# A change to a kernel

A Trainium2 kernel in raw Bass for eight cores. Each change is traced through the code before it is run; then its result is given, and at the end why.

## The inputs

From the reference program:

~~~python
kernel_name = 'mk_macaron_d1_jaxref_1024_1448ea'
def setup_inputs(seed: int = 0):
    np.random.seed(seed)
    _w = jnp.asarray
    def _L0_attn_setup():
        import jax, jax.numpy as jnp
        import numpy as np
        DIM = 1024
        DIM_HEAD = 128
        HEADS = 8
        DIM_INNER = DIM_HEAD * HEADS
        key = jax.random.key(seed)
        k_x, k_qkv, k_out = jax.random.split(key, 3)
        x = jax.random.normal(k_x, (2, 2048, DIM), dtype=jnp.float32)
        gamma = jnp.ones((DIM,), dtype=jnp.float32)
        w_qkv = jax.random.uniform(k_qkv, (DIM_INNER * 3, DIM), dtype=jnp.float32, minval=-1.0, maxval=1.0) / np.sqrt(DIM)
        w_out = jax.random.uniform(k_out, (DIM, DIM_INNER), dtype=jnp.float32, minval=-1.0, maxval=1.0) / np.sqrt(DIM_INNER)
        return {'x': x, 'gamma': gamma, 'w_qkv': w_qkv, 'w_out': w_out}
    _L0_attn_in = _L0_attn_setup()
    def _L0_ffn_setup():
        import jax, jax.numpy as jnp
        import numpy as np
        LORA_DIM = 16
        LORA_TOKEN_INDEX = 1
        B, S, D, H = (4, 2048, 1024, 4096)
        key = jax.random.key(seed)
        ks = jax.random.split(key, 6)
        x = jax.random.normal(ks[0], (B, S, D), dtype=jnp.float32)
        W1 = jax.random.normal(ks[1], (H, D), dtype=jnp.float32) * 0.02
        b1 = jnp.zeros((H,), dtype=jnp.float32)
        W2 = jax.random.normal(ks[2], (D, H), dtype=jnp.float32) * 0.02
        b2 = jnp.zeros((D,), dtype=jnp.float32)
        scale = jnp.asarray(0.001, dtype=jnp.float32)
        return {'x': x, 'W1': W1, 'b1': b1, 'W2': W2, 'b2': b2, 'scale': scale}
    _L0_ffn_in = _L0_ffn_setup()
    _d = {
        "L0_attn_x": _L0_attn_in["x"],
        "L0_attn_gamma": _L0_attn_in["gamma"],
        "L0_attn_w_qkv": _L0_attn_in["w_qkv"],
        "L0_attn_w_out": _L0_attn_in["w_out"],
        "L0_ffn_W1": _L0_ffn_in["W1"],
        "L0_ffn_b1": _L0_ffn_in["b1"],
        "L0_ffn_W2": _L0_ffn_in["W2"],
        "L0_ffn_b2": _L0_ffn_in["b2"],
        "L0_ffn_scale": _L0_ffn_in["scale"],
    }
    _x0 = _d["L0_attn_x"]
    _d["L0_attn_x"] = jax.random.normal(jax.random.fold_in(jax.random.key(seed), 1), (16, 2048, 1024), dtype=_x0.dtype)
    del _x0
    return _d
~~~

## The kernel

This version passes the check below. Parts that the changes do not touch are left out, as marked.

~~~python
import contextlib
import numpy as np
import ml_dtypes
import concourse.bass as bass
import concourse.mybir as mybir
F32 = mybir.dt.float32
BF16 = mybir.dt.bfloat16
AF = mybir.ActivationFunctionType
ALU = mybir.AluOpType
AX = mybir.AxisListType
bfnp = ml_dtypes.bfloat16
DM = 1024
S = 2048
BPC = 2
H = 4096
CC = 8
HC = 32
DH = 128
HEADS = 8
NHALF = 2
HPH = 4
SCALE_ATTN = DH ** -0.5
CUSH = 30.0
NT = 1024
LN_EPS = 1e-5
QO0, K0, V0 = 0, 5 * S, 8 * S
NSLAB = 24
SLABW = 4096
SM_B1, SM_GAM, SM_B2, SM_SCALE, SM_W = 0, HC, HC + CC, HC + 2 * CC, HC + 2 * CC + 1
def host_constants():
    c = {}
    c["ident_bf"] = np.eye(128, dtype=bfnp)
    j = np.arange(128)[None, :]
    k = np.arange(128)[:, None]
    c["tri_bf"] = np.where(j >= k, 1.0, 0.0).astype(bfnp)
    mask = np.zeros((128, 4), np.float32)
    for i in range(4):
        mask[32 * i, i] = 1.0
    c["mask_f32"] = mask
    return c
class Sig:
    def __init__(self, sem, step, known):
        self.sem, self.step, self.known = sem, step, known
        self.seen, self.n = {}, 0
    def up(self, key):
        self.n += self.step
        self.seen[key] = self.n
        return self.step
    def at(self, key):
        return self.known[key] if self.known is not None else 1
COMPUTE_SIGS = (
    "sum_mm", "sq_mm", "tr_mm", "even_mm", "h_mm", "w2_mm", "proj_mm", "nrm_mm", "s_mm", "rs_mm", "pv_mm", "op_mm",
    "sq", "musq", "lnv", "rstd", "lt_ev", "odd", "gelu", "w2_ev", "proj_ev", "proj_evd", "nsq", "bnd_mm", "nmask", "nln", "nsqrt", "exp", "b2h",
    "add", "var", "sub", "xnd", "res", "nmax", "nprod", "nneg", "recip", "hi", "lo", "comb", "take", "oaev", "mask", "tsub", "tok", "lq_ev", "addp", "ope", "resp", "resa", "wbt",
    "cst", "warm", "mcopy", "subp", "xnp", "sqa", "shi", "slo",
)
DMA_SIGS = ("ini", "late", "xp0", "xp1", "xp2", "xp3", "xr0", "xr1", "xr2", "xr3", "evw", "evq", "ev0", "ev1", "xs2", "fl0", "fl1", "wc0", "wc1", "wc2", "last") + tuple(
    f"xl{i}" for i in range(8)) + tuple(f"st{i}" for i in range(8))
def fresh(st, seq, ti):
    return ti == 0 and not (st == "f1" and seq > 0)
def quads(st, seq, ti):
    if fresh(st, seq, ti):
        return [(0, 0), (1, 0), (0, 1), (1, 1)] + [(q, nh) for q in range(2, 8) for nh in range(2)]
    return [(q, nh) for q in range(8) for nh in range(2)]
def chunk_steps(st, seq, ti, q, nh):
    if fresh(st, seq, ti) and q == 0 and (st == "f1" or nh == 1):
        return [(0, 1), (1, 2), (2, 3), (3, 4), (4, 5), (5, 6), (6, 8)]
    if fresh(st, seq, ti) and q == 1 and nh == 0:
        return [(0, 4), (4, 8)]
    return [(0, 8)]
def cold(st, seq, n0):
    return st == "f1" and seq == 0 and n0 < NT
def applied_by_pool(st, seq, n0, cc):
    return cold(st, seq, n0) and 4 <= cc < 7
def next_norms(st, seq, ti):
    if ti == 0:
        return (st, seq, NT), (st, seq, NT + 512)
    if st == "f1":
        return ("at", seq, 0), ("at", seq, 512)
    if seq + 1 < BPC:
        return ("f1", seq + 1, 0), ("f1", seq + 1, 512)
    return None
def weight_uses():
    out = []
    for seq in range(BPC):
        for st in ("f1", "at", "f2"):
            if st == "at":
                for hh, n in [(hh, n) for hh in range(NHALF) for n in (2, 0, 1)] + [(0, 3), (1, 3)]:
                    out.append((("at", seq, hh, n), 16 + hh * 4 + n))
                continue
            for ti in range(2):
                for q in range(8):
                    out.append((("w1", st, seq, ti, q), q))
                for oc in range(8):
                    out.append((("w2", st, seq, ti, oc), 8 + oc))
    return out
USES = weight_uses()
USE_NO = {name: n for n, (name, _) in enumerate(USES)}
FEED = [n for n, (name, _) in enumerate(USES) if name[0] != "at"]
AHEAD = 3
UNITS = [(h, qb) for h in range(HEADS) for qb in range(4)]
def even_on_pe(n):
    kind, st, seq, ti, j = USES[n][0]
    return kind == "w1" and fresh(st, seq, ti) and j < 2
def even_bank(n):
    kind, st, seq, ti, j = USES[n][0]
    return ((5, 4) if st == "f1" else (4, 6))[j]
FIRST = [("v", 0, t) for t in range(8)]
FIRST += [(kind, h, nb) for kind in "qk" for h in range(2) for nb in range(2)]
FIRST += [("q", 0, 2), ("k", 0, 2), ("q", 1, 2), ("k", 1, 2)] + [("v", 0, t) for t in range(8, 12)]
FIRST += [("q", 0, 3), ("k", 0, 3)] + [("v", 0, t) for t in range(12, 16)]
LATER = [("q", 1, 3), ("k", 1, 3)]
LATER += [(kind, h, nb) for kind, h in (("q", 2), ("k", 2), ("q", 3), ("k", 3), ("q", 4), ("k", 4)) for nb in range(4)]
LATER += [("v", 1, t) for t in range(16)]
PART0 = [("p0", qb, oc) for qb in (2, 3) for oc in range(CC)]
for _h in range(5, HEADS):
    LATER += [(kind, _h, nb) for kind in "qk" for nb in range(4)]
    LATER += [PART0.pop(0) for _ in range((4, 4, 2)[_h - 5])]
LATER += PART0
HALVES = [(6, 6, 6, 6)] + [(6, 4, 5, 5)] * 5 + [(6, 5, 5, 2), (3, 3, 8, 8)]
TAIL = [(qb, oc) for oc in range(CC) for qb in (1, 2)] + [(3, oc) for oc in range(CC)]
def tail_on_pool(qb, oc):
    return qb == 2 or (qb == 3 and oc % 2 == 1)
def gathered(qb):
    return qb >= 2
class Order:
    def __init__(self):
        self.items, self.now, self.due, self.open, self.norm_at = [], 0.0, [], False, 0.0
    def settle(self):
        later, held = [], False
        for t, item in sorted(self.due, key=lambda d: d[0]):
            if t <= self.now and not (self.open and item[0] in ("norm", "bound")) and not (held and item[0] == "sq"):
                self.items.append(item)
            else:
                held = held or item[0] == "norm"
                later.append((t, item))
        self.due = later
    def hurry(self, ui):
        self.items += [item for t, item in sorted(self.due, key=lambda d: d[0])
                       if item[0] in ("comb", "tail") and item[3] == ui]
        self.due = [d for d in self.due if not (d[1][0] in ("comb", "tail") and d[1][3] == ui)]
    def add(self, item, time):
        self.items.append(item)
        self.now += time
        self.settle()
    def after(self, time, item):
        self.due.append((self.now + time, item))
# ... lines 148 to 170 left out
        for half in range(2):
# ... lines 172 to 209 left out
SCHED = attn_order()
S_BANK = (0, 1, 2)
SUM_OF = {i[4]: (i[5], i[3] // 4) for i in SCHED if i[0] == "pv"}
LAST_G = {i[5]: i[4] for i in SCHED if i[0] == "pv"}
LAST_OF = {}
# ... lines 215 to 217 left out
LAST_PROJ = [i[1:4] for i in SCHED if i[0] == "proj"][-1]
def emit(tables):
    nc = bass.Bass("TRN2", target_bir_lowering=False)
    C = host_constants()
    xT = nc.dram_tensor("xT", [BPC, CC, 128, S], F32, kind="ExternalInput").ap()
    outT = nc.dram_tensor("outT", [BPC, CC, 128, S], F32, kind="ExternalOutput").ap()
    wall = nc.dram_tensor("wall", [NSLAB, 128, SLABW], F32, kind="ExternalInput").ap()
    smallh = nc.dram_tensor("smallh", [128, SM_W], F32, kind="ExternalInput").ap()
    evd = nc.dram_tensor("evd", [2, 2, 16, DM], BF16, kind="Internal").ap()
    consts = {k: nc.inline_tensor(v, name=k).ap() for k, v in C.items()}
    with contextlib.ExitStack() as ctx:
        def sb(name, shape, dtype):
            return ctx.enter_context(nc.sbuf_tensor(name, shape, dtype))
        R = sb("R", [128, CC * S], F32)
        arena = sb("arena", [128, HC * NT], BF16)
        xn = sb("xn", [128, CC * S], BF16)
# ... lines 234 to 260 left out
        F = [xn[:, 8192 + 4096 * i: 12288 + 4096 * i].bitcast(F32) for i in range(2)]
# ... lines 262 to 265 left out
        ps = [ctx.enter_context(nc.psum_tensor(f"ps{i}", [128, 512], F32)) for i in range(8)]
# ... lines 267 to 269 left out
        for name in COMPUTE_SIGS:
            g[name] = Sig(ctx.enter_context(nc.semaphore(name=name)), 1, tables.get(name))
        for name in DMA_SIGS:
            g[name] = Sig(ctx.enter_context(nc.semaphore(name=name)), 16, tables.get(name))
        def rsl(cc, t0, w=512):
            return R[:, cc * S + t0: cc * S + t0 + w]
        def xsl(st, cc, n0, w=512):
            slot = (n0 // 512) if st == "at" else (n0 // 512) % 2
            c0 = slot * 4096 + cc * 512 + n0 % 512
            return xn[:, c0:c0 + w]
        def h_act(hc, nh):
            return arena[:, hc * NT + nh * 512: hc * NT + (nh + 1) * 512]
# ... lines 282 to 298 left out
        def evicted(e, seq, kind, h, nb):
            name = evicter(kind, h)
            e.wait_ge(g[name].sem, g[name].at((seq, kind, h, nb)))
        def evicter(kind, h):
            return "proj_evd" if h >= (1 if kind == "v" else 2) else "proj_ev"
        def qcol(h, nb):
            return (QO0 + h * S if h < 5 else V0 + (h - 5) * S) + nb * 512
        def kcol(h, t0):
            return K0 + (h % 3) * S + t0
        def vcol(hh, kt):
            return V0 + hh * 4 * S + kt * 512
        def ln_places(st, n0):
            if (st, n0) == ("f2", 0):
                return rstd, tA, ps[7], 6, 7
            if (st, n0) == ("f2", 512):
                return tC, tC, tC, 7, 5
            if n0 % NT == 0:
                return tB, tA, rstd, 6, 7
            return tC, tC, tC, 5, 4 if (st, n0) == ("at", 1536) else 7
        def four_squares(st, seq, n0):
            return n0 < NT and st != "at" and fresh(st, seq, 0)
        def sq_place(st, seq, n0, cc):
            if four_squares(st, seq, n0):
                return xn[:, 4096 + (cc % 4) * 512: 4608 + (cc % 4) * 512]
            return sqt[:, (cc % 2) * 512:(cc % 2 + 1) * 512]
        def pooled(st, seq, n0):
            return not (n0 < NT and st != "at" and fresh(st, seq, 0))
        def split_mean(st, seq, n0):
            return pooled(st, seq, n0) and not (st == "at" and n0 >= NT)
        def square_sum(st, n0):
            return evt[3] if (st, n0) == ("at", 1536) else evt[2]
        def pool_sum(st, seq, n0):
            return (st == "f2" and n0 < NT) or (cold(st, seq, n0) and n0 > 0)
        def even_place(n):
            return ps[even_bank(n)] if even_on_pe(n) else ev[n % 2]
        def lt_place(st, seq):
            return xn[0:16, 6144:7168] if fresh(st, seq, 0) else sqt[0:16, :]
        def odd_at(st, seq):
            return oddc[(2 * seq + (st == "f2")) % 2]
# ... lines 338 to 351 left out
        def attn_slab(e, name):
            n = USE_NO[name]
            e.wait_ge(g[f"wc{n % 3}"].sem, g[f"wc{n % 3}"].at(n))
            return wb[n % 3]
        def tensor_program(pe):
            freed = {}
            def bank_free(b):
                if b in freed:
                    name, key = freed[b]
                    pe.wait_ge(g[name].sem, g[name].at(key))
            def ln_mean(st, seq, n0):
                k = (st, seq, n0)
                src, _, _, b, _ = ln_places(st, n0)
                bank_free(b)
                if pool_sum(st, seq, n0):
                    pe.wait_ge(g["addp"].sem, g["addp"].at((k, 6)))
                elif split_mean(st, seq, n0):
                    pe.wait_ge(g["shi"].sem, g["shi"].at(k))
                    pe.wait_ge(g["slo"].sem, g["slo"].at(k))
                    pe.matmul(ps[b][:, :], meanb[:, :], shi, start=True, stop=False)
                    pe.matmul(ps[b][:, :], meanb[:, :], slo, start=False, stop=True).then_inc(
                        g["sum_mm"].sem, g["sum_mm"].up(k))
                    freed[b] = ("sub", (k, CC - 1))
                    return
                else:
                    pe.wait_ge(g["add"].sem, g["add"].at((k, 6)))
                pe.matmul(ps[b][:, :], meanf[:, :], src[:, :], start=True, stop=True).then_inc(
                    g["sum_mm"].sem, g["sum_mm"].up(k))
                freed[b] = ("sub", (k, CC - 1))
            def ln_square(st, seq, n0, cc):
                k = (st, seq, n0)
                b = ln_places(st, n0)[4]
                if cc == 0:
                    bank_free(b)
                pe.wait_ge(g["sq"].sem, g["sq"].at((k, cc)))
                pe.matmul(ps[b][:, :], meanb[:, :], sq_place(st, seq, n0, cc), start=(cc == 0), stop=(cc == CC - 1)).then_inc(g["sq_mm"].sem, g["sq_mm"].up((k, cc)))
                freed[b] = ("xnd", (st, seq, n0, CC - 1)) if (st, n0) == ("f2", 0) else ("var", k)
            def ln_four(st, seq, n0, half):
                k = (st, seq, n0)
                b = ln_places(st, n0)[4]
                if half == 0:
                    bank_free(b)
                pe.wait_ge(g["sqa"].sem, g["sqa"].at((k, 4 * half + 3)))
                pe.matmul(ps[b][:, :], meanb[:, :], sqt[:, 512:1024], start=(half == 0), stop=(half == 1)).then_inc(
                    g["sq_mm"].sem, g["sq_mm"].up((k, 4 * half + 3)))
                freed[b] = ("var", k)
            def turn_tokens(st, seq):
                pe.wait_ge(g["tok"].sem, g["tok"].at((st, seq)))
                bank_free(token_bank[st])
                for cc in range(CC):
                    i = pe.transpose(token_rows[st][:, cc * 128:(cc + 1) * 128], tk[:, cc * 16:(cc + 1) * 16], ident[:, :])
                i.then_inc(g["tr_mm"].sem, g["tr_mm"].up((st, seq)))
                freed[token_bank[st]] = ("lq_ev", (st, seq))
            def even_row(n):
                _, st, seq, ti, j = USES[n][0]
                pe.wait_ge(g["lt_ev"].sem, g["lt_ev"].at((st, seq)))
                bank_free(even_bank(n))
                pe.matmul(ps[even_bank(n)][:, :], ident[0:16, 0:1].broadcast_to([16, 128]),
                          lt_place(st, seq)[:, j * 512:(j + 1) * 512], start=True, stop=True).then_inc(g["even_mm"].sem, g["even_mm"].up(n))
                freed[even_bank(n)] = ("wbt", (n, 1))
            def w2_side(st, seq, ti, n, t):
                norms = next_norms(st, seq, ti)
                if norms is None:
                    return
                a, b = norms
                for k, n1 in ((a, 2), (b, 7)):
                    if n == n1 and t == 1:
                        ln_four(*k, 0)
                    if n == n1 + 1 and t == 3:
                        ln_four(*k, 1)
                if st == "f1" and ti == 1:
                    for n0, half in {(11, 1): ((1024, 0),), (13, 0): ((1536, 0),), (15, 2): ((1024, 1),)}.get((n, t), ()):
                        ln_four("at", seq, n0, half)
                    if n == 15 and t == 1:
                        ln_mean("at", seq, 1024)
                if n == 3 and t == 1:
                    ln_mean(*a)
                if n == 5 and t == 1:
                    ln_mean(*b)
                if n == 11 and t == 1 and a[0] == "f1" and a[2] == 0:
                    turn_tokens("f1", a[1])
            def ffn(st, seq):
                f = (st, seq)
                for ti in range(2):
                    t0 = ti * NT
                    base = USE_NO[("w1", st, seq, ti, 0)]
                    for n, (q, nh) in enumerate(quads(st, seq, ti)):
                        use = base + q
                        wt = wb[use % 3]
                        n0 = t0 + nh * 512
                        steps = chunk_steps(st, seq, ti, q, nh)
                        if len(steps) == 1:
                            pe.wait_ge(g["xnd"].sem, g["xnd"].at((st, seq, n0, CC - 1)))
                        for c0, c1 in steps:
                            for i in range(4):
                                if c0 == 0:
                                    bank_free(i)
                                for cc in range(c0, c1):
                                    if i == 0 and cc % 4 == 0:
                                        pe.wait_ge(g["wbt"].sem, g["wbt"].at((use, cc // 4)))
                                    if i == 0 and len(steps) > 1:
                                        done = g["xnp" if applied_by_pool(st, seq, n0, cc) else "xnd"]
                                        pe.wait_ge(done.sem, done.at((st, seq, n0, cc)))
                                    m = pe.matmul(ps[i][:, :], wt[:, cc * 512 + i * 128: cc * 512 + (i + 1) * 128],
                                                  xsl(st, cc, n0), start=(cc == 0), stop=(cc == CC - 1))
                                if c1 == CC:
                                    m.then_inc(g["h_mm"].sem, g["h_mm"].up((f, ti, q, nh, i)))
                                    freed[i] = ("gelu", (f, ti, q, nh, i))
                            if cold(st, seq, n0) and n == 0:
                                for cc in {1: (4, 5), 2: (6, 7)}.get(c0, ()):
                                    ln_square(st, seq, 512, cc)
                                if c0 == 4:
                                    ln_mean(st, seq, 512)
                    for n in range(16):
                        oc, nh = n // 2, n % 2
                        use = USE_NO[("w2", st, seq, ti, oc)]
                        wt = wb[use % 3]
                        b = n % 4
                        bank_free(b)
                        pe.wait_ge(g["gelu"].sem, g["gelu"].at((f, ti, 7, nh, 3)))
                        for k in range(HC):
                            if k % 16 == 0:
                                pe.wait_ge(g["wbt"].sem, g["wbt"].at((use, k // 16)))
                            m = pe.matmul(ps[b][:, :], wt[:, k * 128:(k + 1) * 128], h_act(k // 4 + 8 * (k % 4), nh),
                                          start=(k == 0), stop=(k == HC - 1))
                            if k % 8 == 7:
                                if k == HC - 1:
                                    m.then_inc(g["w2_mm"].sem, g["w2_mm"].up((f, ti, oc, nh)))
                                w2_side(st, seq, ti, n, k // 8)
                        freed[b] = ("w2_ev", (f, ti, oc, nh))
            def warm(count):
                for _ in range(count):
                    pe.matmul(ps[0][:, :], meanb[:, :], shi, start=True, stop=True)
            def start():
                for cc in range(CC):
                    ln_square("f1", 0, 0, cc)
                ln_mean("f1", 0, 0)
                warm(16)
                pe.wait_ge(g["ini"].sem, g["ini"].at("all"))
                turn_tokens("f1", 0)
                warm(3)
                even_row(0)
                even_row(1)
                for cc in range(4):
                    ln_square("f1", 0, 512, cc)
                warm(6)
            def attn(seq):
                wo = {}
                def out_projection(qb, oc, b, f0, f1, first, last):
                    if oc == 0:
                        pe.wait_ge(g["oaev"].sem, g["oaev"].at((seq, (12 if f1 == HPH else 28) + qb)))
                    for f8 in range(f0, f1):
                        hh, fc = f8 // HPH, f8 % HPH
                        if hh not in wo:
                            wo[hh] = attn_slab(pe, ("at", seq, hh, 3))
                        o0 = qcol(f8, qb)
                        m = pe.matmul(ps[b][:, :], wo[hh][:, fc * 1024 + oc * 128: fc * 1024 + (oc + 1) * 128],
                                      arena[:, o0:o0 + 512], start=(first and f8 == f0), stop=(last and f8 == f1 - 1))
                    if last and f1 == HPH:
                        m.then_inc(g["op_mm"].sem, g["op_mm"].up((seq, "p0", qb, oc)))
                        freed[b] = ("resa", (seq, "p0", qb, oc))
                    elif last:
                        m.then_inc(g["op_mm"].sem, g["op_mm"].up((seq, qb, oc)))
                        freed[b] = ("ope" if tail_on_pool(qb, oc) else "resa", (seq, qb, oc))
                pe.wait_ge(g["late"].sem, g["late"].at("all"))
                turn, scoring, groups = 0, False, 0
                for item in SCHED:
                    what = item[0]
                    if what in ("proj", "op", "p0", "norm", "bound"):
                        rot = (6, 7) if scoring else (0, 1, 2)
                        b = rot[turn % len(rot)]
                    if what == "proj":
                        _, kind, h, nb, half = item
                        if half == 0:
                            if groups == 3:
                                ln_four("at", seq, 1536, 1)
                                ln_mean("at", seq, 1536)
                            groups += 1
                            bank_free(b)
                            wt = attn_slab(pe, ("at", seq, h // (1 if kind == "v" else 4), "qkv".index(kind)))
                            pe.wait_ge(g["xnd"].sem,
                                       g["xnd"].at(("at", seq, (nb // 4 if kind == "v" else nb) * 512, CC - 1)))
                        for cc in range(4 * half, 4 * half + 4):
                            if kind == "v":
                                m = pe.matmul(ps[b][:, :], xsl("at", cc, nb * 128, 128),
                                              wt[:, cc * 512:(cc + 1) * 512], start=(cc == 0), stop=(cc == CC - 1))
                            else:
                                c0 = cc * 512 + (h % 4) * 128
                                m = pe.matmul(ps[b][:, :], wt[:, c0:c0 + 128], xsl("at", cc, nb * 512),
                                              start=(cc == 0), stop=(cc == CC - 1))
                        if half == 1:
                            m.then_inc(g["proj_mm"].sem, g["proj_mm"].up((seq, kind, h, nb)))
                            freed[b] = (evicter(kind, h), (seq, kind, h, nb))
                            turn += 1
                    elif what == "op":
                        _, _, qb, oc, half = item
                        if half == 0:
                            bank_free(b)
                        out_projection(qb, oc, b, 4 * half, 4 * half + 4, half == 0, half == 1)
                        turn += half
                    elif what == "p0":
                        _, _, qb, oc, _ = item
                        bank_free(b)
                        out_projection(qb, oc, b, 0, HPH, True, True)
                        turn += 1
                    elif what == "norm":
# ... lines 558 to 643 left out
            pe.wait_ge(g["cst"].sem, g["cst"].at("all"))
            warm(14)
            for seq in range(BPC):
                if seq == 0:
# ... lines 648 to 651 left out
        def scalar_program(act):
            held = {}
            def free(name):
                for s, k in held.get(name, ()):
                    act.wait_ge(g[s].sem, g[s].at(k))
            def ln_square(st, seq, n0, cc):
                k = (st, seq, n0)
                r_ready(act, st, seq, n0, cc)
                slot = f"xq{cc % 4}" if four_squares(st, seq, n0) else f"sqt{cc % 2}"
                free(slot)
                act.activation(sq_place(st, seq, n0, cc), rsl(cc, n0), AF.Square).then_inc(g["sq"].sem, g["sq"].up((k, cc)))
                if not pooled(st, seq, n0) or cc % 4 == 3:
                    held[slot] = [("sq_mm", (k, cc))]
                else:
                    held[slot] = [("sqa", (k, max(cc, cc // 4 * 4 + 1)))]
            def ln_musq(st, seq, n0):
                k = (st, seq, n0)
                _, mus, _, b, _ = ln_places(st, n0)
                if mus is tA:
                    free("tA")
                act.wait_ge(g["sum_mm"].sem, g["sum_mm"].at(k))
                act.activation(mus[:, :], ps[b][:, :], AF.Square).then_inc(g["musq"].sem, g["musq"].up(k))
# ... lines 674 to 685 left out
            def ln_squares(st, seq, n0, cc0=0, cc1=CC):
                for cc in range(cc0, cc1):
                    ln_square(st, seq, n0, cc)
# ... lines 689 to 714 left out
            def front(st, seq):
                act.wait_ge(g["cst"].sem, g["cst"].at("warm"))
                act.activation(nrx[:, 0:1], nrx[:, 1:2], AF.Ln).then_inc(g["warm"].sem, g["warm"].up(0))
                ln_squares(st, seq, 0, 0, 4)
                ini = g["ini"]
# ... lines 720 to 735 left out
            def mean_copy(st, seq, n0):
                act.copy(evt[n0 // 512][:, :], ps[ln_places(st, n0)[3]][:, :]).then_inc(
                    g["mcopy"].sem, g["mcopy"].up((st, seq, n0)))
# ... lines 739 to 874 left out
        def vector_program(dve):
            held = {}
            def free(name):
                for s, k in held.get(name, ()):
                    dve.wait_ge(g[s].sem, g[s].at(k))
            def ln_add(st, seq, n0, j):
                k = (st, seq, n0)
                t = ln_places(st, n0)[0]
                if j == 0 and st != "at":
                    r_ready(dve, st, seq, n0, 0)
                if j == 0 or st == "at" or cold(st, seq, n0):
                    r_ready(dve, st, seq, n0, j + 1)
                if j == 0:
# ... lines 888 to 897 left out
            def ln_sum(st, seq, n0):
                for j in range(7):
                    ln_add(st, seq, n0, j)
            def ln_var(st, seq, n0):
                k = (st, seq, n0)
                dve.wait_ge(g["musq"].sem, g["musq"].at(k))
                dve.wait_ge(g["sq_mm"].sem, g["sq_mm"].at((k, CC - 1)))
                _, mus, _, _, b = ln_places(st, n0)
                dve.tensor_sub(mus[:, :], ps[b][:, :], mus[:, :]).then_inc(g["var"].sem, g["var"].up(k))
            def ln_one(st, seq, n0, cc):
                k = (st, seq, n0)
                _, _, dev, b, _ = ln_places(st, n0)
                if cc == 0:
                    dve.wait_ge(g["rstd"].sem, g["rstd"].at(k))
                    free("tB")
                    free("xn")
                t = tB if cc % 2 == 0 else tA
                mine = [c for c in range(cc) if c % 2 == cc % 2 and not applied_by_pool(st, seq, n0, c)]
                if mine:
                    dve.wait_ge(g["xnd"].sem, g["xnd"].at((st, seq, n0, mine[-1])))
                dve.tensor_sub(t[:, :], rsl(cc, n0), ps[b][:, :]).then_inc(g["sub"].sem, g["sub"].up((k, cc)))
                dve.wait_ge(g["sub"].sem, g["sub"].at((k, cc)))
                if st == "at":
                    i = dve.scalar_tensor_tensor(xsl(st, cc, n0), t[:, :], gamc[:, cc:cc + 1], dev[:, :], ALU.mult,
                                                 ALU.mult)
                else:
                    i = dve.tensor_mul(xsl(st, cc, n0), t[:, :], dev[:, :])
                i.then_inc(g["xnd"].sem, g["xnd"].up((st, seq, n0, cc)))
                held["tB"] = [("xnd", (st, seq, n0, CC - 1))]
                if dev is tC:
                    held["tC"] = [("xnd", (st, seq, n0, CC - 1))]
            def first_tokens(st, seq):
# ... lines 930 to 940 left out
                held["tk"] = [("tok", (st, seq)), ("tr_mm", (st, seq)), ("odd", (st, seq))]
            def ln_apply(st, seq, n0, c0=0):
                for cc in range(c0, CC):
                    if not applied_by_pool(st, seq, n0, cc):
                        ln_one(st, seq, n0, cc)
            def make(n, half):
                kind, st, seq, ti, j = USES[n][0]
                if half == 0:
                    if even_on_pe(n):
                        dve.wait_ge(g["even_mm"].sem, g["even_mm"].at(n))
                    else:
                        dve.wait_ge(g[f"ev{n % 2}"].sem, g[f"ev{n % 2}"].at(n))
                    dve.wait_ge(g["odd"].sem, g["odd"].at((st, seq)))
                    if n >= 3:
                        name, key = released(n - 3)
                        dve.wait_ge(g[name].sem, g[name].at(key))
                dve.wait_ge(g[f"fl{half}"].sem, g[f"fl{half}"].at(n))
                odd = odd_at(st, seq)
                i0 = j // 2 + (4 if kind == "w2" else 0)
                for k in range(4):
                    cc = half * 4 + k
                    i = dve.scalar_tensor_tensor(wb[n % 3][:, cc * 512:(cc + 1) * 512], even_place(n)[:, :],
                                                 odd[:, i0 * 8 + cc: i0 * 8 + cc + 1],
                                                 F[half][:, k * 512:(k + 1) * 512], ALU.mult, ALU.add)
                i.then_inc(g["wbt"].sem, g["wbt"].up((n, half)))
            def make_slab(n):
                make(n, 0)
                make(n, 1)
            def w2_side(st, seq, ti, n):
                norms = next_norms(st, seq, ti)
                if norms is not None:
                    a, b = norms
                    for j in range(4 * n, 4 * n + 4):
                        if j < 7:
                            ln_add(*a, j)
                        elif j < 14:
                            ln_add(*b, j - 7)
                    if n == 4:
                        ln_var(*a)
                    if n == 8:
                        ln_var(*b)
                    if n == 5 and a[0] == "f1" and a[2] == 0:
                        first_tokens("f1", a[1])
                    for c in (2 * (n - 5), 2 * (n - 5) + 1):
                        if 0 <= c < CC:
                            ln_one(*a, c)
                        if CC <= c < 2 * CC:
                            ln_one(*b, c - CC)
                if st == "f1" and ti == 1:
                    for j in {13: range(6), 14: (6,)}.get(n, ()):
                        ln_add("at", seq, 1024, j)
                    for j in {14: range(6), 15: (6,)}.get(n, ()):
                        ln_add("at", seq, 1536, j)
                    if n == 14:
                        ln_var("at", seq, 1024)
                ahead = USE_NO[("w2", st, seq, ti, 0)] + n // 2 + 2
                if ahead < len(USES) and USES[ahead][0][0] != "at":
                    make(ahead, n % 2)
            def ffn(st, seq):
                f = (st, seq)
                for ti in range(2):
                    t0 = ti * NT
                    base = USE_NO[("w1", st, seq, ti, 0)]
                    if fresh(st, seq, ti):
                        dve.wait_ge(g["evw"].sem, g["evw"].at((st, seq)))
                        if not cold(st, seq, 512):
                            ln_var(st, seq, 512)
                            make_slab(base + 1)
                        else:
                            make(base + 1, 0)
                            ln_one(st, seq, 512, 0)
                            make(base + 1, 1)
                        ln_apply(st, seq, 512, 1 if cold(st, seq, 512) else 0)
                        make_slab(base + 2)
                    for m in range(3 if fresh(st, seq, ti) else 2, 10):
                        make_slab(base + m)
                    held["xn"] = [("h_mm", (f, ti, 7, 1, 3))]
                    for n in range(16):
                        oc, nh = n // 2, n % 2
                        n0 = t0 + nh * 512
                        dve.wait_ge(g["w2_ev"].sem, g["w2_ev"].at((f, ti, oc, nh)))
                        dve.tensor_add(rsl(oc, n0), rsl(oc, n0), evt[n % 2][:, :]).then_inc(
                            g["res"].sem, g["res"].up((seq, st, oc, n0)))
                        w2_side(st, seq, ti, n)
            def start():
                ln_sum("f1", 0, 0)
                ln_var("f1", 0, 0)
                first_tokens("f1", 0)
                ln_one("f1", 0, 0, 0)
                ln_one("f1", 0, 0, 1)
                make(0, 0)
                ln_one("f1", 0, 0, 2)
                ln_one("f1", 0, 0, 3)
                make(0, 1)
                ln_one("f1", 0, 0, 7)
                ln_var("f1", 0, 512)
            def attn(seq):
                def residual(key, qb, oc, b):
                    dve.wait_ge(g["op_mm"].sem, g["op_mm"].at(key))
                    if key == (seq, 3, oc):
                        dve.wait_ge(g["resa"].sem, g["resa"].at((seq, "p0", 3, oc)))
                    dve.tensor_add(rsl(oc, qb * 512), rsl(oc, qb * 512), ps[b][:, :]).then_inc(
                        g["resa"].sem, g["resa"].up(key))
                for cc in range(CC):
                    ln_one("at", seq, 1024, cc)
                    if cc == 2:
                        ln_var("at", seq, 1536)
                ln_apply("at", seq, 1536)
                held["nsq"] = [("xnd", ("at", seq, 1536, CC - 1))]
                dve.wait_ge(g["late"].sem, g["late"].at("all"))
                turn, scoring = 0, False
                for item in SCHED:
                    what = item[0]
                    if what == "s" and not scoring:
                        scoring, turn = True, 0
                    if what in ("op", "p0", "norm", "bound"):
                        rot = (6, 7) if scoring else (0, 1, 2)
                        b = rot[turn % len(rot)]
                    if what == "proj" and item[4] == 1:
                        _, kind, h, nb, half = item
                        b = ((6, 7) if scoring else (0, 1, 2))[turn % (2 if scoring else 3)]
                        turn += 1
                        if evicter(kind, h) == "proj_evd":
                            dve.wait_ge(g["proj_mm"].sem, g["proj_mm"].at((seq, kind, h, nb)))
                            if kind == "q" and h >= 5 and nb == 0:
                                dve.wait_ge(g["pv_mm"].sem, g["pv_mm"].at((seq, LAST_G[15])))
                            if kind == "k" and h >= 3 and nb == 0:
                                dve.wait_ge(g["pv_mm"].sem, g["pv_mm"].at((seq, LAST_G[4 * (h - 3) + 3])))
                            if kind == "q":
                                i = dve.tensor_scalar_mul(arena[:, qcol(h, nb):qcol(h, nb) + 512], ps[b][:, :],
                                                          float(SCALE_ATTN))
                            else:
                                c0 = kcol(h, nb * 512) if kind == "k" else vcol(h, nb)
                                i = dve.tensor_copy(arena[:, c0:c0 + 512], ps[b][:, :])
                            i.then_inc(g["proj_evd"].sem, g["proj_evd"].up((seq, kind, h, nb)))
                    elif what == "op" and item[4] == 1:
                        turn += 1
                        residual((seq, item[2], item[3]), item[2], item[3], b)
                    elif what == "p0":
                        turn += 1
                        residual((seq, "p0", item[2], item[3]), item[2], item[3], b)
                    elif what == "sq":
                        _, kind, h, nb = item
                        evicted(dve, seq, kind, h, nb)
                        if nb == 0:
                            free("nsq")
                            held["nsq"] = [("nrm_mm", (seq, kind, h))]
                        c0 = qcol(h, nb) if kind == "q" else kcol(h, nb * 512)
                        dve.tensor_mul(nsq[nb], arena[:, c0:c0 + 512], arena[:, c0:c0 + 512]).then_inc(
                            g["nsq"].sem, g["nsq"].up((seq, kind, h, nb)))
                    elif what == "norm":
                        _, kind, h = item
                        w = "qk".index(kind)
                        turn += 1
                        dve.wait_ge(g["nrm_mm"].sem, g["nrm_mm"].at((seq, kind, h)))
                        dve.reduce_max(nrm[:, w:w + 1], ps[b][:, :], AX.X).then_inc(
# ... lines 1097 to 1136 left out
                for n, (qb, oc) in enumerate(TAIL):
# ... lines 1138 to 1140 left out
                    if (qb, oc) == (1, 1):
                        ln_var("f2", seq, 0)
                    if (qb, oc) == (1, 2):
                        first_tokens("f2", seq)
                    for cc in {(1, 3): (0, 1), (1, 4): (2, 3)}.get((qb, oc), ()):
                        ln_one("f2", seq, 0, cc)
                    if (qb, oc) == (1, 5):
                        make(slab, 0)
                    for cc in {(1, 5): (4,), (1, 6): (5, 6), (1, 7): (7,)}.get((qb, oc), ()):
                        ln_one("f2", seq, 0, cc)
                    if (qb, oc) == (3, 2):
                        make(slab, 1)
# ... lines 1153 to 1158 left out
        def gpsimd_program(pool):
            held = {}
            def attn_load(n):
                sig, key = released(n - 3)
                pool.wait_ge(g[sig].sem, g[sig].at(key))
                ld = g[f"wc{n % 3}"]
                pool.dma_start(wb[n % 3][:, :], wall[USES[n][1]], max_dma_last_dim=4096).then_inc(ld.sem, ld.up(n))
            def ln_add(st, seq, n0, j):
                k = (st, seq, n0)
                t = ln_places(st, n0)[0]
                if cold(st, seq, n0) and j == 0:
                    r_ready(pool, st, seq, n0, 0)
                r_ready(pool, st, seq, n0, j + 1)
# ... lines 1172 to 1178 left out
                i.then_inc(g["addp"].sem, g["addp"].up((k, j)))
            def ln_apply(st, seq, n0):
                dev = ln_places(st, n0)[2]
                pool.wait_ge(g["mcopy"].sem, g["mcopy"].at((st, seq, n0)))
                pool.wait_ge(g["rstd"].sem, g["rstd"].at((st, seq, n0)))
                if n0 > 0:
                    pool.wait_ge(g["even_mm"].sem, g["even_mm"].at(1))
                    pool.wait_ge(g["evw"].sem, g["evw"].at((st, seq)))
                for cc in range(CC):
                    if applied_by_pool(st, seq, n0, cc):
                        t = evt[2]
                        if held.get("t"):
                            pool.wait_ge(g["xnp"].sem, g["xnp"].at(held["t"]))
                        pool.tensor_sub(t[:, :], rsl(cc, n0), evt[n0 // 512][:, :]).then_inc(
                            g["subp"].sem, g["subp"].up((st, seq, n0, cc)))
                        pool.wait_ge(g["subp"].sem, g["subp"].at((st, seq, n0, cc)))
                        pool.tensor_mul(xsl(st, cc, n0), t[:, :], dev[:, :]).then_inc(
                            g["xnp"].sem, g["xnp"].up((st, seq, n0, cc)))
                        held["t"] = (st, seq, n0, cc)
            def start():
                cst = g["cst"]
                pool.memset(nrx[:, 0:4], 1.0).then_inc(cst.sem, cst.up("warm"))
                pool.memset(shi, 1.0)
                pool.memset(meanb[:, :], 1.0 / DM)
# ... lines 1203 to 1207 left out
                for j in range(7):
                    ln_add("f1", 0, 512, j)
                ln_apply("f1", 0, 0)
                ln_apply("f1", 0, 512)
            def add_squares(k, c0, c1):
                s = square_sum(k[0], k[2])
                for cc in range(c0, c1):
                    if cc % 4 == 0:
                        continue
# ... lines 1217 to 1257 left out
            def attn(seq):
                first = USE_NO[("at", seq, 0, 2)]
                slab_of = {("at", seq, hh, m): n for n, (name, _) in enumerate(USES) for hh in range(2) for m in range(4)
                           if name == ("at", seq, hh, m)}
                pool.wait_ge(g["late"].sem, g["late"].at("all"))
                for item in SCHED:
                    what = item[0]
                    if what == "proj":
                        _, kind, h, nb, half = item
                        m, hh = "qkv".index(kind), h // (1 if kind == "v" else 4)
                        n = slab_of[("at", seq, hh, m)] + 3
                        if LAST_OF[(m, hh)] == item and n < first + 8:
                            attn_load(n)
                    elif what == "s" and item[3] >= 4 * item[2]:
                        _, h, qb, kt, gi, ui = item
                        c0 = (gi % 8) * 512 + 128 * (kt - 4 * qb)
                        pool.wait_ge(g["exp"].sem, g["exp"].at((seq, gi)))
                        pool.tensor_mul(pb[:, c0:c0 + 128], pb[:, c0:c0 + 128], tri[:, :]).then_inc(
                            g["mask"].sem, g["mask"].up((seq, gi)))
                    elif what == "op" and item[4] == 0 and item[3] >= 2:
                        ln_add("f2", seq, 0, item[3] - 2)
                ln_add("f2", seq, 0, 6)
                for i, (qb, oc) in enumerate([t for t in TAIL if tail_on_pool(*t)]):
                    pool.wait_ge(g["ope"].sem, g["ope"].at((seq, qb, oc)))
                    pool.wait_ge(g["resa"].sem, g["resa"].at((seq, "p0", qb, oc)))
                    pool.tensor_add(rsl(oc, qb * 512), rsl(oc, qb * 512), evt[i % 4][:, :]).then_inc(
                        g["resp"].sem, g["resp"].up((seq, qb, oc)))
                    if qb == 2 and oc > 0:
                        ln_add("f2", seq, 512, oc - 1)
            start()
            for seq in range(BPC):
                f1(seq)
                attn(seq)
                for ti in range(2):
                    if seq + 1 == BPC and ti == 1:
                        continue
                    a, b = next_norms("f2", seq, ti)
                    add_squares(a, 0, 4)
                    for oc in range(CC):
                        if oc == 1:
                            split_sum(a)
                            add_squares(a, 4, 8)
                        if oc == 2:
                            split_sum(b)
                        if oc == 3:
                            add_squares(b, 0, 8)
                        pool.wait_ge(g["res"].sem, g["res"].at((seq, "f2", oc, ti * NT + 512)))
                        st = g[f"st{oc}"]
                        pool.dma_start(outT[seq][oc][:, ti * NT:(ti + 1) * NT], rsl(oc, ti * NT, NT)).then_inc(
                            st.sem, st.up((seq, ti)))
                        for back in range(CC):
                            if seq + 1 < BPC and (back == oc - 1 or back == oc == CC - 1):
                                st, ld = g[f"st{back}"], g[f"xl{back}"]
                                pool.wait_ge(st.sem, st.at((seq, ti)))
                                pool.dma_start(rsl(back, ti * NT, NT),
                                               xT[seq + 1][back][:, ti * NT:(ti + 1) * NT]).then_inc(
                                    ld.sem, ld.up((seq + 1, ti)))
            for oc in range(CC):
                pool.wait_ge(g[f"st{oc}"].sem, g[f"st{oc}"].n)
        def sync_program(sp):
            R3 = R[:, :].rearrange("p (cc s) -> p cc s", cc=CC)
            def x_block(blk):
                for c in range(4):
                    s = g[f"xr{c}" if blk else f"xp{c}"]
                    sp.dma_start(R3[:, 2 * c:2 * c + 2, blk * 512:(blk + 1) * 512],
                                 xT[0][2 * c:2 * c + 2, :, blk * 512:(blk + 1) * 512].rearrange(
                                     "c p s -> p c s")).then_inc(s.sem, s.up(c))
            def even_load(k, n):
                kind, st, seq, ti, j = USES[n][0]
                par, t, q = (2 * seq + (st == "f2")) % 2, 2 * (j // 2), 0
                sig = g["evw"]
                if kind == "w2":
                    t, q, sig = t + 8, 1, g["evq"]
                sp.wait_ge(sig.sem, sig.at((st, seq)))
                before = [m for m in FEED[:k] if m % 2 == n % 2 and not even_on_pe(m)]
                if before:
                    sp.wait_ge(g["wbt"].sem, g["wbt"].at((before[-1], 1)))
                ld = g[f"ev{n % 2}"]
                sp.dma_start(ev[n % 2][:, :],
                             evd[par][q][t:t + 1, (j % 2) * 512:(j % 2 + 1) * 512].broadcast_to([128, 512])).then_inc(
                    ld.sem, ld.up(n))
            x_block(0)
            for k, n in enumerate(FEED):
                name, slab = USES[n]
                if k == 1:
                    late = g["late"]
                    for dst, src in ((tri[:, :], consts["tri_bf"]), (cols[:, 2:6], consts["mask_f32"])):
                        sp.dma_start(dst, src).then_inc(late.sem, late.up("all"))
                if 2 <= k < 2 + CC:
                    s = g["xs2"]
                    sp.dma_start(rsl(k - 2, NT, NT), xT[0][k - 2][:, NT:S]).then_inc(s.sem, s.up(k - 2))
                if not even_on_pe(n):
                    even_load(k, n)
                for half in range(2):
                    if k > 0:
                        sp.wait_ge(g["wbt"].sem, g["wbt"].at((FEED[k - 1], half)))
                    if name[:2] == ("w1", "f2") and name[3:] == (0, 0):
                        sp.wait_ge(g["proj_mm"].sem, g["proj_mm"].at((name[2],) + LAST_PROJ))
                    ld = g[f"fl{half}"]
                    sp.dma_start(F[half][:, :], wall[slab][:, half * 2048:(half + 1) * 2048]).then_inc(ld.sem, ld.up(n))
                    if k == 0 and half == 0:
                        x_block(1)
            last = g["last"]
            for oc in range(CC):
                for nh in range(2):
                    n0 = NT + nh * 512
                    sp.wait_ge(g["res"].sem, g["res"].at((BPC - 1, "f2", oc, n0)))
                    sp.dma_start(outT[BPC - 1][oc][:, n0:n0 + 512], rsl(oc, n0)).then_inc(last.sem, last.up((oc, nh)))
            sp.wait_ge(last.sem, last.n)
        with nc.Block() as block:
            block.tensor(tensor_program)
            block.scalar(scalar_program)
            block.vector(vector_program)
            block.gpsimd(gpsimd_program)
            block.sync(sync_program)
        counts = {name: s.seen for name, s in g.items()}
    return nc, counts
def build():
    _, counts = emit({})
    nc, _ = emit(counts)
    return nc
def weight_slabs(w_qkv, w_out, w1, w2):
    f32 = np.float32
    out = np.empty((NSLAB, 128, SLABW), f32)
    out[0:8] = np.asarray(w1, f32).reshape(8, 512, CC, 128).transpose(0, 3, 2, 1).reshape(8, 128, SLABW)
    out[8:16] = np.asarray(w2, f32).reshape(CC, 128, 4, 8, 128).transpose(0, 4, 3, 2, 1).reshape(8, 128, SLABW)
    qkv = np.asarray(w_qkv, f32).reshape(3, 2, 512, CC, 128).transpose(1, 0, 4, 3, 2).reshape(2, 3, 128, SLABW)
    wo = np.asarray(w_out, f32).reshape(DM, 2, 4, 128).transpose(1, 3, 2, 0).reshape(2, 128, SLABW)
    for hh in range(NHALF):
        out[16 + hh * 4:19 + hh * 4] = qkv[hh]
        out[19 + hh * 4] = wo[hh]
    return out
def shard_inputs(L0_attn_x, L0_attn_gamma, L0_attn_w_qkv, L0_attn_w_out,
                 L0_ffn_W1, L0_ffn_b1, L0_ffn_W2, L0_ffn_b2, L0_ffn_scale):
    f32 = np.float32
    com = {
        "wall": weight_slabs(L0_attn_w_qkv, L0_attn_w_out, L0_ffn_W1, L0_ffn_W2),
        "smallh": np.ascontiguousarray(np.concatenate([
            np.asarray(L0_ffn_b1, f32).reshape(HC, 128).T,
            np.asarray(L0_attn_gamma, f32).reshape(CC, 128).T,
            np.asarray(L0_ffn_b2, f32).reshape(CC, 128).T,
            np.broadcast_to(np.asarray(L0_ffn_scale, f32).reshape(1, 1), (128, 1)),
        ], axis=1)),
    }
    x = np.asarray(L0_attn_x, f32)
    maps = []
    for core in range(x.shape[0] // BPC):
        xs = x[core * BPC:(core + 1) * BPC]
        xTc = np.ascontiguousarray(xs.transpose(0, 2, 1)).reshape(BPC, CC, 128, S)
        maps.append({**com, "xT": xTc})
    return maps
def gather_outputs(results):
    outs = []
    for r in results:
        o = np.asarray(r["outT"]).reshape(BPC, DM, S).transpose(0, 2, 1)
        outs.append(o)
    return np.ascontiguousarray(np.concatenate(outs, axis=0))
from concourse.bass_utils import run_bass_kernel_spmd
def kernel(**inputs):
    maps = shard_inputs(**inputs)
    nc = build()
    res = run_bass_kernel_spmd(nc, maps, core_ids=list(range(8)))
    return gather_outputs(res.results)
~~~

## The check

Each version is built for the chip and then run in the instruction-level simulator with its race detector on. The run must end, and the outputs must be finite and agree with the reference within bounds. A version can fail by a data race, a semaphore race, a deadlock, NaN or inf, wrong values, a read of memory that it has not written, or a refusal by the build. The simulator fills memory that was never written with NaN and refuses most reads of bytes that still belong to an earlier tile.

## Change 1, to the kernel above

~~~diff
--- before.py
+++ after.py
@@ -71,7 +71,7 @@
 def cold(st, seq, n0):
     return st == "f1" and seq == 0 and n0 < NT
 def applied_by_pool(st, seq, n0, cc):
-    return cold(st, seq, n0) and 4 <= cc < 7
+    return cold(st, seq, n0) and 3 <= cc < 7
 def next_norms(st, seq, ti):
     if ti == 0:
         return (st, seq, NT), (st, seq, NT + 512)
@@ -460,7 +460,7 @@
                             if cold(st, seq, n0) and n == 0:
                                 for cc in {1: (4, 5), 2: (6, 7)}.get(c0, ()):
                                     ln_square(st, seq, 512, cc)
-                                if c0 == 4:
+                                if c0 == 3:
                                     ln_mean(st, seq, 512)
                     for n in range(16):
                         oc, nh = n // 2, n % 2
@@ -494,7 +494,7 @@
                 even_row(1)
                 for cc in range(4):
                     ln_square("f1", 0, 512, cc)
-                warm(6)
+                warm(2)
             def attn(seq):
                 wo = {}
                 def out_projection(qb, oc, b, f0, f1, first, last):
@@ -1008,9 +1008,9 @@
                             make_slab(base + 1)
                         else:
                             make(base + 1, 0)
-                            ln_one(st, seq, 512, 0)
+                            ln_var(st, seq, 512)
                             make(base + 1, 1)
-                        ln_apply(st, seq, 512, 1 if cold(st, seq, 512) else 0)
+                        ln_apply(st, seq, 512)
                         make_slab(base + 2)
                     for m in range(3 if fresh(st, seq, ti) else 2, 10):
                         make_slab(base + m)
@@ -1030,10 +1030,8 @@
                 ln_one("f1", 0, 0, 1)
                 make(0, 0)
                 ln_one("f1", 0, 0, 2)
-                ln_one("f1", 0, 0, 3)
                 make(0, 1)
                 ln_one("f1", 0, 0, 7)
-                ln_var("f1", 0, 512)
             def attn(seq):
                 def residual(key, qb, oc, b):
                     dve.wait_ge(g["op_mm"].sem, g["op_mm"].at(key))
@@ -1337,6 +1335,7 @@
                              evd[par][q][t:t + 1, (j % 2) * 512:(j % 2 + 1) * 512].broadcast_to([128, 512])).then_inc(
                     ld.sem, ld.up(n))
             x_block(0)
+            x_block(1)
             for k, n in enumerate(FEED):
                 name, slab = USES[n]
                 if k == 1:
@@ -1355,8 +1354,6 @@
                         sp.wait_ge(g["proj_mm"].sem, g["proj_mm"].at((name[2],) + LAST_PROJ))
                     ld = g[f"fl{half}"]
                     sp.dma_start(F[half][:, :], wall[slab][:, half * 2048:(half + 1) * 2048]).then_inc(ld.sem, ld.up(n))
-                    if k == 0 and half == 0:
-                        x_block(1)
             last = g["last"]
             for oc in range(CC):
                 for nh in range(2):
~~~

### Trace

1. Hunks in order:
 - `applied_by_pool`: range 4..6 becomes 3..6 for cold blocks (f1, seq 0, n0 = 0 and 512). Touches `xn`, `evt[2]`, `tA`, and the signals `xnd`/`sub` and `xnp`/`subp`.
 - PE: `ln_mean(st, seq, 512)` moves from after step c0 = 4 to after c0 = 3. Touches bank 5 and `sum_mm`.
 - PE: `warm(6)` becomes `warm(2)`. Touches bank 0, `meanb`, `shi`.
 - DVE ffn: `ln_one(.., 512, 0)` between the halves of slab 1 becomes `ln_var(.., 512)`, and `ln_apply` starts at 0. Touches bank 7, `tC`, `tB`.
 - DVE start: `ln_one(.., 0, 3)` and `ln_var(.., 512)` are removed.
 - SP: `x_block(1)` goes directly after `x_block(0)`. Touches `R` and `xr0..3`.

2. Coverage of chunk 3. DVE start now applies 0, 1, 2, 7 at n0 = 0. Pool's `ln_apply` loops all cc and takes 3, 4, 5, 6. At n0 = 512, DVE's `ln_apply` takes 0, 1, 2, 7 and Pool takes 3..6. Every chunk has exactly one writer.

3. Does PE wait on the right signal for chunk 3? The line is `done = g["xnp" if applied_by_pool(st, seq, n0, cc) else "xnd"]`, run per cc when `len(steps) > 1`. Quad (0,0) has seven steps, (1,0) has two, (0,1) has seven. So `xnp` of (0,3) is waited on in quad (0,0) and `xnp` of (512,3) in quad (0,1). Quad (1,1) has one step and waits only on `xnd` 7, but PE is past all the `xnp` waits by then. Each signal is still raised by one engine, so the recorded counts stay in order.

4. Scratch tiles on DVE. For cc = 7 at n0 = 0, `mine` was [1, 3] and is now [1]. `tA` was last used by cc 1, and the wait on `xnd` of 1 covers it. At n0 = 512, cc 0 runs `free("tB")`, which waits `xnd` of (0,7), the last apply of block 0, so both `tB` and `tA` are free. Then cc 2 waits on 0 and cc 7 waits on 1. Nothing is left unwaited.

5. Scratch on Pool. cc 3 is now the first use of `evt[2]` in block 0. Each later cc waits `xnp` of `held["t"]`, which carries across the two blocks: 3, 4, 5, 6, then (512,3) waits on (0,6). `tensor_sub` reads `R`, `evt` and SBUF only, as Pool requires.

6. Does Pool's new write of `xsl("f1", 3, 512)` hit live squares? That place is columns 4096 + 1536 = 5632..6143. `sq_place` for cc % 4 = 3 is 4096 + 1536 as well, so squares 3 and 7 of both blocks lived there. Pool waits `rstd` of 512. Its chain runs back through `var` of 512, and `ln_var` waits `sq_mm` of (512,7). PE matmuls complete in program order, so all square reads are finished. The token row at 6144..7167 is chunks 4 and 5, still guarded by `even_mm` and `evw`. The overlap is real and ordered.

7. Pool's read of `rsl(3, 0)` and `rsl(3, 512)`: it follows `rstd`, which follows ACT's squares over all eight chunks, each after `r_ready`. For 512, Pool's own `ln_add` also calls `r_ready`. A later residual write to those columns follows `h_mm`, behind PE's `xnp` wait.

8. The moved `ln_mean`. Bank 5 held even row 0 (`even_bank(0)` is 5), so `freed[5]` is `("wbt", (0, 1))`. Formerly step c0 = 4 had already waited `wbt` (0,1); does the earlier place lose it? `ln_mean` itself calls `bank_free(b)`, so it waits for `make(0, 1)`. DVE issues that after `ln_one` 0, 1, `make(0, 0)`, `ln_one` 2, none of which needs anything PE issues later. It also waits `addp` (512,6), which Pool raises before either `ln_apply`. The source `tC` is thus complete.

9. Could that order lock PE and Pool? Step c0 = 3 waits `xnp` (0,3); Pool needs its seven adds (loads `xr0..3`), `mcopy` and `rstd` of block 0. Those come from statistics PE issued in `start()`. No edge returns to `sum_mm` of 512.

10. The moved `ln_var(512)`. It needs `musq` of 512 (after `sum_mm`, PE step c0 = 3) and `sq_mm` (512,7), issued after step c0 = 2. PE gets there with `xnd` 0, 1, 2, `wbt` (0,0), `wbt` (0,1), `xnp` 3, ACT's `sq` (512,4) to (512,7) and Pool's `addp` (512,6). DVE has raised its share in `start()`. In front of `ln_var` now stand the `evw` wait and `make(1, 0)`, which waits `even_mm(1)` (PE, in `start()`), `odd`, and `fl0` of slab 1. SP sends that load after `wbt` (0,0), already raised. Bank 7 is read with `tC`, and the next PE writer of bank 7 waits `var`.

11. Is `evw` itself behind `var` of 512? The producer of `evw` is in left-out lines (front, tokens). A cycle would need ACT to issue the store after its rstd of 512. Printed lines place `lt_ev` early: PE's `even_row(0)` waits `lt_ev` and precedes `ln_square` 512 cc 0, whose `sq_mm` frees the slot for ACT's square (512,4). So the row's eviction comes before ACT's squares 4..7, if ACT does both. The store's own position is unseen and remains a residual risk; no printed line makes the cycle.

12. Slab 1, second half. `wbt` (1,1) is needed by PE in quad (1,0), after `sum_mm` of 512. DVE reaches `make(1, 1)` once `ln_var` has `musq`. The removed order demanded `rstd` of 512 there, a longer chain, so this dependency became weaker. `ln_apply(512)` then waits `rstd`, which ACT can give after `var`.

13. Order of `ln_var` against its readers: `ln_one(512, 0)` now follows `ln_var` in program order and waits `rstd`. Had it stayed between the halves with `ln_var` behind it, DVE would block; the diff moves both. The non-cold path still does `ln_var` then `make_slab`, and its `ln_apply` default c0 = 0 matches the old argument.

14. `x_block(1)` writes `R` columns 512..1023 of each chunk, untouched before, one DMA per `xr` semaphore, without waits. Slab 0's `fl0` load only comes later in issue. No consumer relies on issue order, since readers wait on their own semaphores.

15. `warm(2)`: those matmuls write bank 0 with start and stop and signal nothing. The first `h` matmul there has `start=True`. Fewer of them affects only the clock.

16. Bank conflict check: even row 0 in bank 5 is last read by `make(0, 1)`, before the mean. Bank 4 holds row 1 until `wbt` (1,1), and the mean of 512 does not use it. Open groups in banks 0..3 and bank 7 are separate from bank 5; the Trainium skill's PSUM page says a starting matmul clears bits only in its own 2 KiB bank, so the partial sums there survive.

17. Weighing. All printed dependencies close. The riskiest new access is Pool's write of chunk 3 at 512 over the squares, closed by `pool.wait_ge(g["rstd"].sem, ...)` through `ln_var`'s `sq_mm` wait. The remaining doubt is a deadlock if the unseen `evw` store sits behind the rstd of 512, or an unseen wait on a key that no longer exists. The forecast is a pass.

Verdict before the run: it passes the check (chance of passing: 87 in 100).

### Result

The version passed the check. It also gave the right result on a Trainium2 chip.

## Why change 1 passed

A near version failed with a data race:

~~~text
RaceCondition: Single-core race (core 0)
WRITE(xn) without proper synchronization with prior op READ(xn) which is PE instruction #78, but this WRITE is only synchronized with PE instructions through #51.
Prior Instruction I-152 :  PE Matmult out=[dt.float32@ps3_set:[[512, 128], [1, 512]]] in=[dt.bfloat16@xn_set+1536:[[16384, 128], [1, 512]], dt.bfloat16@wb0_set+1920:[[4096, 128], [1, 128]]] start_tensor_calc=False stop_tensor_calc=False tile_size=(128, 128) tile_position=(0, 0) 
[cut]
~~~

From that version to this one:

~~~diff
--- before.py
+++ after.py
@@ -1031,5 +1031,4 @@
                 make(0, 0)
                 ln_one("f1", 0, 0, 2)
-                ln_one("f1", 0, 0, 3)
                 make(0, 1)
                 ln_one("f1", 0, 0, 7)
~~~

The easiest place to break is ownership of chunk 3 in block 0. `applied_by_pool` now returns true for it, and Pool and PE follow: Pool's `ln_apply` writes the chunk, and PE picks its signal by `done = g["xnp" if applied_by_pool(st, seq, n0, cc) else "xnd"]`. DVE's `start()` does not consult it; it lists chunks by hand, so deleting `ln_one("f1", 0, 0, 3)` is what leaves a single writer, the one PE waits for.

The near version kept that call. The message's read is `xn_set+1536` with `wb0_set+1920` into `ps3_set`: 3·512 = 1536 and 3·512 + 3·128 = 1920, so chunk 3, i = 3, of quad (0, 0). PE had waited only for `xnp` of that chunk, which orders Pool's write before the read. The printed part of the message does not name the writer, but the one call that the repair deletes does: it is DVE's write of the chunk in `ln_one`. Counting PE's matmuls and transposes from 1, #51 is `even_row(0)`, whose `even_mm` DVE had waited for in `make(0, 0)`, and #78 is the chunk 3, i = 3 matmul. The rule comes from the code and the message: every write of a chunk must be ordered against PE's reads, and `xnp` orders only Pool's.

In the kernel before the change DVE also wrote chunk 3, but Pool did not, and PE waited on `xnd` for it.

The trace in hindsight. The forecast was right. Step 2 decided it by listing the writers per block, with step 3 matching PE's signal to them. Step 16 is false in one place: "Open groups in banks 0..3 and bank 7". The group in bank 7 had closed: `ln_square` of (512, 7) carries `stop=True` and is issued after step c0 = 2, before the mean after c0 = 3. Step 11 rested on left-out lines for the `evw` store; the pass shows no such deadlock, and no missing key. Steps 6 and 12 use the unprinted code that turns `var` into `rstd`. Step 17 named the squares' overlap as the riskiest access; the near run instead points at the double writer that step 2 had excluded.

To carry over. When a predicate that splits chunks between two engines changes, check every hand-written list of chunks against it, so that each chunk has one writer and the reader waits on that writer's signal.
